# A change to a kernel

A Trainium2 kernel in raw Bass. Each change is traced through the code before it is run; then its result is given, and at the end why.

## The inputs

The reference program's inputs, by name, type and shape:

~~~text
x: float32 [32, 32, 128]
cond_1024: float32 [32, 128]
mask_BxSxSx11_ik0: int32 [32, 32, 32, 11]
L1_cond_Wc: float32 [128, 768]
L1_cond_bc: float32 [768]
L1_cond_Wq: float32 [128, 128]
L1_cond_bq: float32 [128]
L1_cond_Wk: float32 [128, 128]
L1_cond_bk: float32 [128]
L1_cond_Wv: float32 [128, 128]
L1_cond_bv: float32 [128]
L1_cond_Wo: float32 [128, 128]
L1_cond_bo: float32 [128]
L1_cond_W1: float32 [128, 512]
L1_cond_b1: float32 [512]
L1_cond_W2: float32 [512, 128]
L1_cond_b2: float32 [128]
L2_cond_W_self: float32 [128, 256]
L2_cond_b_self: float32 [128]
L2_cond_w_bias: float32 [11]
L2_cond_b_bias: float32 []
L2_cond_Wq: float32 [2, 128, 128]
L2_cond_bq: float32 [2, 128]
L2_cond_Wk: float32 [2, 128, 128]
L2_cond_bk: float32 [2, 128]
L2_cond_Wout: float32 [2, 16, 8, 128]
L2_cond_bout: float32 [2, 128]
L3_cond_norm1_w: float32 [128]
L3_cond_film1_w: float32 [128, 256]
L3_cond_film1_b: float32 [256]
L3_cond_q_w: float32 [128, 128]
L3_cond_q_b: float32 [128]
L3_cond_k_w: float32 [128, 128]
L3_cond_k_b: float32 [128]
L3_cond_v_w: float32 [128, 128]
L3_cond_v_b: float32 [128]
L3_cond_proj_w: float32 [128, 128]
L3_cond_proj_b: float32 [128]
L3_cond_norm2_w: float32 [128]
L3_cond_film2_w: float32 [128, 256]
L3_cond_film2_b: float32 [256]
L3_cond_mlp_w1: float32 [128, 512]
L3_cond_mlp_b1: float32 [512]
L3_cond_mlp_w2: float32 [512, 128]
L3_cond_mlp_b2: float32 [128]
~~~

## The kernel

This version passes the check below. Parts that the changes do not touch are left out, as marked.

~~~python
from contextlib import ExitStack
import numpy as np
import concourse.bass as bass
# ... lines 4 to 9 stand in the diff
B, S, D = 32, 32, 128
P = 128
BT = P // S
NT = B // BT
NC = 2
T = NT // NC
CB = T * BT
CW = T * P
NH, DH = 16, 8
J, R = 4, 4
MLP = 4
NONGT = 20
NL = 11
VW = R * DH + R
NEG = -9000000000000000.0
LN_EPS, RMS_EPS = 1e-5, 1e-6
# ... lines 26 to 38 stand in the diff
for _name, _n in (("bc", 6), ("bq1", 1), ("bk1", 1), ("bv1", 1), ("bo1", 1), ("b11", 4), ("b21", 1),
                  ("bself", 1), ("bq2", 2), ("bk2", 2), ("n1w", 1), ("f1b", 2), ("bq3", 1), ("bk3", 1),
                  ("bv3", 1), ("n2w", 1), ("f2b", 2), ("b13", 4), ("b23", 1)):
    COLS[_name] = (sum(n for _, n in COLS.values()), _n)
NCOL = sum(n for _, n in COLS.values())
def _places(parts):
    at, out = 0, {}
# ... lines 46 to 53 left out
CAT, CN = _places((("ident", P), ("sel", NT * B), ("rmask", R)))
def build(nc, x, cond, condT, adj, cols, w1, w2, w3, consts, selT_d, rows, wb, out):
    ctx = ExitStack()
    with ctx:
        def sb(name, shape, dt=F32):
            return ctx.enter_context(nc.sbuf_tensor(name, shape, dt))
        def sem(name):
            return ctx.enter_context(nc.semaphore(name))
        def sems(name):
            return [sem(f"{name}{c}") for c in range(NC)]
        def per_chunk(name, shape, dt=F32):
            return [sb(f"{name}{c}", shape, dt) for c in range(NC)]
        bank = [[ctx.enter_context(nc.psum_tensor(f"bank{c}_{i}", [P, CW], F32)) for i in range(4)]
                for c in range(NC)]
        cst = sb("cst", [P, CN])
        ident = cst[:, CAT["ident"]:CAT["ident"] + P]
        sel = cst[:, CAT["sel"]:CAT["sel"] + NT * B].rearrange("p (t b) -> p t b", t=NT)
        rmask = cst[:, CAT["rmask"]:CAT["rmask"] + R]
        selT = sb("selT", [B, NT * P])
        col = sb("col", [P, NCOL])
# ... lines 74 to 80 stand in the diff
        adjs = sb("adjs", [P, NT, S * NL], I32)
        edges = sb("edges", [P, NT, S])
        ebias = sb("ebias", [P, NT, S])
        score = sb("score", [B, D])
        iscore = sb("iscore", [B, D])
        rclip = sb("rclip", [B, D])
        lnr = sb("lnr", [B, D])
        rzero = sb("rzero", [B, D])
        logk = sb("logk", [B, D])
        work = sb("work", [B, D])
        top8 = sb("top8", [B, 8])
        selsc = sb("selsc", [B, D])
# ... lines 93 to 105 stand in the diff
        bvp = sb("bvp", [P, D])
        bv3b = sb("bv3b", [P, P])
        bout = sb("bout", [P, D])
        xin = per_chunk("xin", [P, T, D])
        xres = per_chunk("xres", [P, T, D])
        st = per_chunk("st", [P, T, 6])
        mv = per_chunk("mv", [P, T, 2])
        var = per_chunk("var", [P, T])
        rstd = per_chunk("rstd", [P, T])
# ... lines 115 to 121 stand in the diff
        pr = per_chunk("pr", [P, J, T, R, S])
        pr2 = per_chunk("pr2", [P, J, T, R, S])
        mx = per_chunk("mx", [P, J, T * R])
        pT = [kx[0][c][:, :, :, :].rearrange("p (j b) r k -> p j (b r k)", j=J) for c in range(NC)]
        rs = per_chunk("rs", [P, 2, T * 2 * R])
        y = [per_chunk(f"y{a}_", [P, T, 2, 2, R * DH]) for a in range(2)]
        yT = [xn[c][:, :, :].rearrange("p t d -> p (t d)") for c in range(NC)]
# ... lines 129 to 135 stand in the diff
        sm3 = per_chunk("sm3", [P, T])
        p3 = per_chunk("p3", [P, T, BT, S])
        v3 = vS[0]
        ld_x = sems("ld_x")
        ld_cond, ld_const, ld_selT, ld_cols, ld_w1, ld_w2, ld_w3, ld_adj = (sem(n) for n in (
# ... lines 141 to 158 stand in the diff
             "selft_mm", "rel_done", "sc3_mm", "mx3_done", "sub3", "exp3", "sum3", "nrm3",
             "pt3_done", "y3_mm", "stored"))
        def colof(name, i=0):
            at = COLS[name][0] + i
            return col[:, at:at + 1]
        def keys_of(a):
# ... lines 165 to 170 stand in the diff
        def _(sp):
            xv = x.rearrange("(t p) d -> p t d", p=P)
            sp.dma_start(cst[:, :], consts).then_inc(ld_const, 16)
            for c in CH:
                sp.dma_start(xin[c][:, :, :], xv[:, T * c:T * c + T, :]).then_inc(ld_x[c], 16)
            sp.dma_start(selT[:, :], selT_d).then_inc(ld_selT, 16)
            sp.dma_start(w1s[:, :], w1).then_inc(ld_w1, 16)
            sp.dma_start(w3s[:, :], w3).then_inc(ld_w3, 16)
            sp.dma_start(adjs[:, :, :], adj.rearrange("(t p) e -> p t e", p=P)).then_inc(ld_adj, 16)
            sp.dma_start(wbb[:, :], wb.partition_broadcast(P)).then_inc(ld_adj, 16)
            sp.dma_start(rowb[:, :, :].rearrange("p a d -> p (a d)"),
                         rows.partition_broadcast(P)).then_inc(ld_w3, 16)
            sp.dma_start(w2s[:, :], w2).then_inc(ld_w2, 16)
            ov = out.rearrange("(t p) d -> p t d", p=P)
            for c in CH:
                sp.wait_ge(x_ready[c], 6)
                sp.dma_start(ov[:, T * c:T * c + T, :], xres[c][:, :, :]).then_inc(stored[c], 16)
            for c in CH:
                sp.wait_ge(stored[c], 16)
# ... lines 190 to 195 stand in the diff
                pool.wait_ge(pool_chain, steps[0])
            for c in CH:
                for a in range(2):
                    chain(pool.memset(vb[a][c][:, :, :, :, :], 0.0))
                    chain(pool.memset(pr2[c][:, :, :, :, NONGT:], 0.0) if a == 0
# ... lines 201 to 210 stand in the diff
            pool.tensor_scalar(bqs[:, 3:4], colof("bq3"), D ** -0.5, None, ALU.mult).then_inc(bqs_done, 1)
            def inverse_root(n, c):
                pool.wait_ge(aggr[c], n + 1)
                if n < 2:
                    chain(pool.tensor_scalar(var[c][:, :], mv[c][:, :, 1], LN_EPS, None, ALU.add))
                else:
                    chain(pool.tensor_tensor(var[c][:, :], mv[c][:, :, 0], mv[c][:, :, 0], ALU.mult))
# ... lines 218 to 233 stand in the diff
                    f0 = y[0][c][:, :, :, :, :].rearrange("p t h j d -> p (t h j d)")
                    f1 = y[1][c][:, :, :, :, :].rearrange("p t h j d -> p (t h j d)")
                    pool.tensor_tensor(f0, f0, f1, ALU.add).then_inc(ysum[c], 1)
# ... lines 237 to 239 left out
        def _(act):
# ... lines 241 to 246 left out
            act.activation(expc[:, :], condc[:, :], ACT.Exp, scale=-1.0).then_inc(negexp, 1)
            def evac_qkv(a, c):
                i, n = buf(a), a
                sc = (1.0 / DH, DH ** -0.5, DH ** -0.5, D ** -0.5)[a]
                act.wait_ge(qkv_mm[c], 3 * n + 1)
# ... lines 252 to 265 stand in the diff
                    act.wait_ge(sub_done[c], 4 * a + j + 1)
                    v = w[c][:, j, :, :, 0:kn].rearrange("p t r k -> p (t r) k")
                    act.activation(v, v, ACT.Exp).then_inc(exp_done[c], 1)
            def evac_weights(a, c):
                for j in range(J):
                    act.wait_ge(pt_mm[c], 4 * a + j + 1)
                    act.activation(pT[c][:, j, :], bank[c][j][:, :], ACT.Copy).then_inc(pt_in[c], 1)
            def gelus(m, c):
                name = ("b11", "b13")[m]
                for i in range(MLP):
                    act.wait_ge(up_mm[c], MLP * m + i + 1)
                    act.activation(hid[c][:, i, :], bank[c][(i + 1) % 4][:, :], ACT.Gelu,
                                   bias=colof(name, i)).then_inc(gelu_done[c], 1)
            act.wait_ge(bqs_done, 1)
            def stage(name, c):
# ... lines 281 to 286 left out
                elif name == "yt0":
                    act.wait_ge(yt_mm[c], 1)
                    act.activation(yT[c], bank[c][2][:, :], ACT.Identity, bias=colof("bv1"))\
                        .then_inc(yt_in[c], 1)
                elif name in ("up0", "up1"):
                    gelus(int(name[-1]), c)
                elif name == "x1t":
                    act.wait_ge(x1t_mm[c], 1)
                    act.activation(xm[c][:, :], bank[c][0][:, :], ACT.Copy).then_inc(x1t_in[c], 1)
                elif name == "self":
                    act.wait_ge(self_mm[c], 1)
                    act.activation(xm[c][:, :], bank[c][2][:, :], ACT.Identity, bias=colof("bself"))\
                        .then_inc(self_in[c], 1)
# ... lines 300 to 309 stand in the diff
        def _(dve):
            count = [0]
            def chain(ins):
                count[0] += 1
                ins.then_inc(l0_chain, 1)
                dve.wait_ge(l0_chain, count[0])
            def edge_bias(c):
# ... lines 317 to 320 left out
                dve.tensor_tensor(wlab[c], lab, wbb[:, 0:NL].unsqueeze(1).to_broadcast([P, T * S, NL]), ALU.mult)
                chain(dve.tensor_reduce(e, lab, AX.X, ALU.add))
                dve.tensor_reduce(eb, wlab[c], AX.X, ALU.add)
                chain(dve.tensor_scalar(e, e, 0.0, NEG, ALU.is_le, ALU.mult))
# ... lines 325 to 334 stand in the diff
            dve.tensor_tensor(siluc[:, :], expc[:, :], condc[:, :], ALU.mult).then_inc(silu_done, 1)
            dve.wait_ge(ld_cols, 16)
            dve.tensor_copy(bv3b[:, :], colof("bv3").to_broadcast([P, P])).then_inc(bias_done, 1)
            dve.wait_ge(score_mm, 1)
            dve.tensor_scalar(score[:, :], bank[0][0][0:B, 0:D], 1.0 / S, None, ALU.mult).then_inc(score_in, 1)
# ... lines 340 to 345 left out
            for i in range(TOPK // 8):
                src = logk if i == 0 else work
# ... lines 348 to 351 left out
            dve.tensor_reduce(sums[:, 0:1], score[:, :], AX.X, ALU.add)
            chain(dve.scalar_tensor_tensor(out=selsc[:, :], in0=logk[:, :], scalar=thr, in1=score[:, :],
                                           op0=ALU.is_ge, op1=ALU.mult))
            dve.scalar_tensor_tensor(out=cmask[:, :], in0=logk[:, :], scalar=thr, in1=keepc[:, :],
                                     op0=ALU.is_ge, op1=ALU.mult)
# ... lines 357 to 363 stand in the diff
                    last = dve.bn_stats(st[c][:, t, :], xres[c][:, t, :])
                last.then_inc(stats[c], 1)
                dve.wait_ge(stats[c], n + 1)
                for t in range(T):
                    last = dve.bn_aggr(mv[c][:, t, :], st[c][:, t, :])
                last.then_inc(aggr[c], 1)
            def apply_norm(n, c):
                dve.wait_ge(rstd_done[c], n + 1)
                for t in range(T):
                    if n < 2:
                        last = dve.tensor_scalar(xn[c][:, t, :], xres[c][:, t, :], mv[c][:, t, 0:1],
                                                 rstd[c][:, t:t + 1], ALU.subtract, ALU.mult)
                    else:
                        last = dve.tensor_scalar(xn[c][:, t, :], xres[c][:, t, :], rstd[c][:, t:t + 1],
                                                 None, ALU.mult)
                last.then_inc(xn_done[c], 1)
            def modulate(n, c):
                scale, shift = ((mods[:, 1, :], mods[:, 0, :]), (mods[:, 4, :], mods[:, 3, :]),
                                (films[:, 0, :], films[:, 1, :]), (films[:, 2, :], films[:, 3, :]))[n]
                mine = slice(CB * c, CB * c + CB)
                xv = xm[c][:, :].rearrange("p (b s) -> p b s", s=S)
                dve.wait_ge(xt_done[c], n + 1)
                dve.tensor_tensor(xv, bank[c][0][:, :].rearrange("p (b s) -> p b s", s=S),
                                  scale[:, mine].unsqueeze(2).to_broadcast([P, CB, S]), ALU.mult)\
                    .then_inc(mod_half[c], 1)
# ... lines 389 to 410 stand in the diff
                    return bank[c][j][:, 0:T * R * kn].rearrange("p (g k) -> p g k", k=kn)
                def wgt(j):
                    return w[c][:, j, :, :, 0:kn].rearrange("p t r k -> p (t r) k")
                def bias(j):
                    dve.wait_ge(logits[c], 4 * a + j + 1)
                    eb = edgeb[c][:, a - 1, :, 0:kn].unsqueeze(2).to_broadcast([P, T, R, kn])
                    dve.tensor_tensor(w[c][:, j, :, :, 0:kn],
                                      bank[c][j][:, 0:T * R * kn].rearrange("p (t r k) -> p t r k", t=T, r=R),
                                      eb, ALU.add).then_inc(biased[c], 1)
                def largest(j):
                    if a == 0:
                        dve.wait_ge(logits[c], 4 * a + j + 1)
                    else:
                        dve.wait_ge(biased[c], 4 * (a - 1) + j + 1)
                    dve.tensor_reduce(mx[c][:, j, :], psum(j) if a == 0 else wgt(j), AX.X, ALU.max)\
                        .then_inc(max_done[c], 1)
                def less(j):
                    dve.wait_ge(max_done[c], 4 * a + j + 1)
                    dve.tensor_tensor(wgt(j), psum(j) if a == 0 else wgt(j),
                                      mx[c][:, j, :].unsqueeze(2).to_broadcast([P, T * R, kn]),
                                      ALU.subtract).then_inc(sub_done[c], 1)
                for j in range(J + 2):
                    if a > 0 and j < J:
                        bias(j)
                    if 1 <= j <= J:
# ... lines 436 to 443 stand in the diff
                    pv = bank[c][h][:, 0:T * 2 * VW].rearrange("p (g w) -> p g w", w=VW)
                    dve.wait_ge(pv_mm[c], n)
                    dve.reciprocal(rs[c][:, h, :].rearrange("p (g r) -> p g r", r=R),
                                   pv[:, :, R * DH:VW]).then_inc(rs_done[c], 1)
                    dve.wait_ge(rs_done[c], n)
                    yv = y[buf(a)][c][:, :, h, :, :].rearrange("p t j (r d) -> p t j r d", d=DH)
                    rv = rs[c][:, h, :].rearrange("p (t j r o) -> p t j r o", t=T, j=2, o=1)\
                        .to_broadcast([P, T, 2, R, DH])
                    dve.tensor_tensor(yv, pv[:, :, 0:R * DH].rearrange("p (t j) (r d) -> p t j r d", t=T, d=DH),
                                      rv, ALU.mult).then_inc(y_done[c], 1)
            def gate(m, c):
                src, name, k = ((bank[c][3], "bo1", 2), (bank[c][1], "b21", 5))[m]
                dve.wait_ge((wo_mm, down_mm)[m][c], 1)
# ... lines 457 to 461 left out
            def residual(n, src, done, at, c):
                dve.wait_ge(done[c], at)
                dve.tensor_tensor(xres[c][:, :, :], src[c].rearrange("p (t d) -> p t d", d=D),
                                  xres[c][:, :, :], ALU.add).then_inc(x_ready[c], 1)
            bank_of = [[bank[c][i][:, :] for c in CH] for i in range(4)]
            dve.wait_ge(mods_mm, 1)
            dve.wait_ge(ld_cols, 16)
            for k in range(6):
                last = dve.tensor_scalar(mods[:, k, :], bank[1][0][:, B * k:B * k + B], colof("bc", k),
                                         1.0 if k in (1, 4) else 0.0, ALU.add, ALU.add)
            for k in range(4):
                b = colof(("f1b", "f2b")[k // 2], k % 2)
                src = bank[1][0][:, B * (6 + k):B * (6 + k) + B]
                last = dve.tensor_scalar(films[:, k, :], src, b, 1.0 if k % 2 == 0 else 0.0, ALU.add, ALU.add)
            chain(last)
            dve.tensor_scalar(films[:, 0, :], films[:, 0, :], colof("n1w"), None, ALU.mult)
            dve.tensor_scalar(films[:, 2, :], films[:, 2, :], colof("n2w"), None, ALU.mult)\
                .then_inc(mods_done, 1)
            dve.wait_ge(mods_done, 1)
            for c in CH:
# ... lines 482 to 493 stand in the diff
                dve.tensor_reduce(mx3[c][:, :], sc, AX.X, ALU.max).then_inc(mx3_done[c], 1)
                dve.wait_ge(mx3_done[c], 1)
                dve.tensor_tensor(s3[c][:, :, :], sc, mx3[c][:, :].unsqueeze(2).to_broadcast([P, T, S]),
                                  ALU.subtract).then_inc(sub3[c], 1)
                dve.wait_ge(exp3[c], 1)
                dve.tensor_reduce(sm3[c][:, :], s3[c][:, :, :], AX.X, ALU.add).then_inc(sum3[c], 1)
# ... lines 500 to 506 left out
                for b4 in range(BT):
                    rows4 = slice(S * b4, S * b4 + S)
                    last = dve.transpose(p3[c][rows4, :, b4, :], s3[c][rows4, :, :])
                last.then_inc(pt3_done[c], 1)
            def stage(name, c):
                if name in ("stats0", "stats1", "stats2", "stats3"):
                    normalise(int(name[-1]), c)
# ... lines 514 to 522 stand in the diff
                    outputs(int(name[-1]), c)
                elif name == "wo0":
                    gate(0, c)
# ... lines 526 to 531 stand in the diff
                    gate(1, c)
                elif name == "res1":
# ... lines 534 to 541 stand in the diff
                    dve.wait_ge(ysum[c], 2)
                    dve.tensor_tensor(xn[c][:, :, :].rearrange("p t d -> p (t d)"), bank[c][2][:, :],
                                      y[0][c][:, :, :, :, :].rearrange("p t h j d -> p (t h j d)"),
                                      ALU.add).then_inc(rel_done[c], 1)
                    dve.wait_ge(rel_done[c], 1)
                    dve.scalar_tensor_tensor(out=xres[c][:, :, :], in0=xn[c][:, :, :], scalar=0.0,
                                             in1=xres[c][:, :, :], op0=ALU.max, op1=ALU.add)\
                        .then_inc(x_ready[c], 1)
                elif name == "qkv3":
                    dve.wait_ge(qkv_mm[c], 12)
                    dve.tensor_tensor(v3[c][:, :, :], bank[c][3][:, :].rearrange("p (t d) -> p t d", d=D),
                                      bvp[:, :].unsqueeze(1).to_broadcast([P, T, D]), ALU.add)\
                        .then_inc(v_in[c], 1)
                elif name == "score3":
# ... lines 556 to 564 stand in the diff
        def _(pe):
            def w1of(name, i=0, n=D):
                return w1s[:, W1AT[name] + i * D:W1AT[name] + i * D + n]
# ... lines 568 to 571 left out
            def turn(dst, src, c):
                for t in range(T):
                    last = pe.transpose(dst[:, P * t:P * t + P], src(t), ident)
                return last
            pe.wait_ge(ld_const, 16)
            for t in range(NT):
                if t % T == 0:
                    pe.wait_ge(ld_x[t // T], 16)
                last = pe.matmul(bank[0][0][0:B, 0:D], sel[:, t, :], xin[t // T][:, t % T, :],
                                 start=(t == 0), stop=(t == NT - 1))
            last.then_inc(score_mm, 1)
# ... lines 583 to 586 left out
            pe.wait_ge(ld_w3, 32)
            for k in range(4):
                last = pe.matmul(bank[1][0][:, B * (6 + k):B * (7 + k)], w3of(("film1", "film2")[k // 2], k % 2),
# ... lines 590 to 600 stand in the diff
            pe.matmul(bank[0][2][:, 0:D], w3of("wvT"), w3of("wp"), start=True, stop=True)
            pe.matmul(bank[0][2][0:B, D:2 * D], condc[:, :], w2of("wsq"), start=True, stop=True)
            pe.wait_ge(bias_done, 1)
            pe.matmul(bank[0][2][:, 2 * D:3 * D], bv3b[:, :], w3of("wp"), start=True, stop=True)\
                .then_inc(l3w_mm, 1)
            def xn_turn(n, c):
                pe.wait_ge(xn_done[c], n + 1)
                turn(bank[c][0], lambda t: xn[c][:, t, :], c).then_inc(xt_done[c], 1)
            def qkv(a, c):
# ... lines 610 to 615 stand in the diff
                    if a == 2:
                        pe.wait_ge(q_in[c], a)
# ... lines 618 to 624 stand in the diff
                    pe.wait_ge(k_in[c], a)
                pe.matmul(bank[c][2][:, 0:CB * kn], wk,
                          src[:, :].rearrange("p (b s) -> p b s", s=S)[:, :, 0:kn],
                          start=True, stop=True).then_inc(qkv_mm[c], 1)
                if a == 2:
                    pe.wait_ge(v_in[c], a)
                for t in range(T):
                    last = pe.matmul(bank[c][3][:, P * t:P * t + P], src[:, P * t:P * t + P], wv,
                                     start=True, stop=True)
# ... lines 634 to 640 stand in the diff
                    pe.wait_ge(q_in[c], 3)
                    pe.wait_ge(k_in[c], 3)
                    pe.wait_ge(v_in[c], 3)
                if a == 2:
                    pe.wait_ge(y_done[c], 4)
                for j in range(J):
                    rows4 = slice(S * j, S * j + S)
                    for t in range(T):
                        for b4 in range(BT):
                            b = BT * t + b4
                            last = pe.matmul(
# ... lines 652 to 654 left out
                    last.then_inc(logits[c], 1)
            def turn_weights(a, c):
                w = pr if a == 0 else pr2
                for j in range(J):
                    pe.wait_ge(exp_done[c], 4 * a + j + 1)
# ... lines 660 to 666 stand in the diff
                        for g in range(2):
                            for b4 in range(BT):
                                j = 2 * h + g
                                at = VW * (2 * t + g)
                                last = pe.matmul(
# ... lines 672 to 674 left out
                    last.then_inc(pv_mm[c], 1)
            def mlp(m, c):
                w = (w1of, w3of)[m]
                pe.wait_ge(xm_done[c], (2, 4)[m])
                for i in range(MLP):
                    pe.matmul(bank[c][(i + 1) % 4][:, :], w("w1", i), xm[c][:, :], start=True, stop=True)\
# ... lines 681 to 690 stand in the diff
                    xn_turn(int(name[-1]), c)
                elif name in ("qkv0", "qkv1", "qkv2", "qkv3"):
                    qkv(int(name[-1]), c)
                elif name in ("soft0", "soft1", "soft2"):
# ... lines 695 to 704 left out
                elif name == "wo0":
                    pe.wait_ge(yt_in[c], 1)
                    pe.matmul(bank[c][3][:, :], w1of("wo"), yT[c], start=True, stop=True)\
                        .then_inc(wo_mm[c], 1)
                elif name in ("res0", "res1"):
                    pe.wait_ge(gate_done[c], 1 + int(name[-1]))
                    turn(bank[c][0], lambda t: xm[c][:, P * t:P * t + P], c).then_inc(gt_mm[c], 1)
                elif name in ("up0", "up1"):
                    mlp(int(name[-1]), c)
                elif name in ("down0", "down1"):
                    mlp_down(int(name[-1]), c)
                elif name == "x1t":
                    pe.wait_ge(x_ready[c], 3)
# ... lines 718 to 729 stand in the diff
                    turn(bank[c][2], lambda t: xm[c][:, P * t:P * t + P], c).then_inc(selft_mm[c], 1)
                elif name == "score3":
                    pe.wait_ge(q_in[c], 4)
                    pe.wait_ge(k_in[c], 4)
                    for t in range(T):
# ... lines 735 to 741 stand in the diff
                    pe.wait_ge(pt3_done[c], 1)
                    pe.wait_ge(v_in[c], 4)
                    for t in range(T):
                        last = pe.matmul(bank[c][1][:, P * t:P * t + P],
# ... lines 746 to 754 stand in the diff
    def n(name):
        return np.asarray(a[name])
    def split(w):
        return np.concatenate([w[i:i + D] for i in range(0, w.shape[0], D)], axis=1)
    def cat(*parts):
        return np.ascontiguousarray(np.concatenate(parts, axis=1))
# ... lines 761 to 769 left out
    w2 = cat(wself[:, :D].T, wself[:, D:].T, wq2[0].T, wq2[1].T, wk2[0].T, wk2[1].T, wout[0].T, wout[1].T)
    w3 = cat(n("L3_cond_film1_w"), n("L3_cond_q_w"), n("L3_cond_k_w"), n("L3_cond_v_w").T,
             n("L3_cond_proj_w"), n("L3_cond_film2_w"), n("L3_cond_mlp_w1"), split(n("L3_cond_mlp_w2")))
    ident = np.eye(P, dtype=np.float32)
    member = np.zeros((B, NT * P), np.float32)
    for b in range(B):
        member[b, S * b:S * b + S] = 1.0
    sel = np.concatenate([member[:, P * t:P * t + P].T for t in range(NT)], axis=1)
# ... lines 778 to 784 stand in the diff
        "x": n("x").reshape(B * S, D), "cond": cond, "condT": np.ascontiguousarray(cond.T),
        "adj": n("mask_BxSxSx11_ik0").reshape(B * S, S * NL), "cols": cols, "w1": w1, "w2": w2, "w3": w3,
        "consts": cat(ident, sel, rmask), "selT_d": member, "rows": rows, "wb": wb,
    }
def kernel(**inputs):
# ... lines 790 to 797 left out
    done = run_bass_kernel_spmd(nc, [{f"in_{k}": v for k, v in arrays.items()}], core_ids=[0])
    return done.results[0]["out"].reshape(B, S, D)
~~~

## The check

Each version is built for the chip and then run in the instruction-level simulator with its race detector on. The run must end, and the outputs must be finite and agree with the reference within bounds. A version can fail by a data race, a semaphore race, a deadlock, NaN or inf, wrong values, a read of memory that it has not written, or a refusal by the build. The simulator fills memory that was never written with NaN and refuses most reads of bytes that still belong to an earlier tile.

## Change 1, to the kernel above

~~~diff
--- before.py
+++ after.py
@@ -4,6 +4,7 @@
 from concourse import mybir
 F32 = mybir.dt.float32
 I32 = mybir.dt.int32
+BF16 = mybir.dt.bfloat16
 ALU = mybir.AluOpType
 ACT = mybir.ActivationFunctionType
 AX = mybir.AxisListType
@@ -26,13 +27,14 @@
 LN_MIN = 2.0 ** -64
 LOG_TINY, LOG_HUGE = -103.97, 88.8
 KEEP = 0.9
+PARTS = 3
 TOPK = D // 2
 ORDER = ("stats0", "apply0", "mod0", "qkv0", "soft0", "turn0", "values0", "yt0", "wo0", "res0",
          "stats1", "apply1", "mod1", "up0", "down0", "res1",
          "x1t", "rowsum", "self", "qkv1", "qkv2", "soft1", "turn1", "values1",
          "soft2", "turn2", "values2", "rel",
          "stats2", "apply2", "mod2", "qkv3", "score3", "y3",
-         "stats3", "apply3", "mod3", "up1", "down1", "res3")
+         "stats3", "apply3", "mod3", "up1", "down1")
 def schedule():
     return [(name, c) for name in ORDER for c in range(NC)]
 COLS = {}
@@ -74,7 +76,7 @@
         w1s = sb("w1s", [P, W1N])
         w2s = sb("w2s", [P, W2N])
         w3s = sb("w3s", [P, W3N])
-        rowb = sb("rowb", [P, 3, D])
+        rowb = sb("rowb", [P, 4, D])
         wbb = sb("wbb", [P, NL + 1])
         condr = sb("condr", [B, D])
         condc = sb("condc", [P, B])
@@ -93,13 +95,18 @@
         sums = sb("sums", [B, 4])
         keepc = sb("keepc", [B, D])
         cmask = sb("cmask", [B, D])
+        selTb = sb("selTb", [PARTS * B, NT * P], BF16)
+        cmaskb = sb("cmaskb", [PARTS * B, D], BF16)
+        qselfb = sb("qselfb", [PARTS * B, D], BF16)
+        rest = sb("rest", [B, 4, D])
         negc = sb("negc", [P, B])
         expc = sb("expc", [P, B])
         siluc = sb("siluc", [P, B])
         mods = sb("mods", [P, 6, B])
         films = sb("films", [P, 4, B])
         bqs = sb("bqs", [P, 4])
-        ones32 = sb("ones32", [P, B])
+        ones96 = sb("ones96", [P, PARTS * B])
+        kbias = sb("kbias", [P, 3, R])
         half = sb("half", [P, T])
         qself = sb("qself", [B, D])
         wvp = sb("wvp", [P, D])
@@ -115,7 +122,7 @@
         xn = per_chunk("xn", [P, T, D])
         xm = per_chunk("xm", [P, CW])
         qT = [per_chunk(f"qT{a}_", [P, CW]) for a in range(2)]
-        kT = [per_chunk(f"kT{a}_", [P, CW]) for a in range(2)]
+        kT = per_chunk("kT", [P, CW])
         vS = [per_chunk(f"vS{a}_", [P, T, D]) for a in range(2)]
         kx = [per_chunk("kx0_", [P, CB, R, S]), per_chunk("kx1_", [P, CB, R, NONGT])]
         vb = [per_chunk(f"vb{a}_", [P, T, BT, J, VW]) for a in range(2)]
@@ -129,7 +136,7 @@
         wlab = [kx[0][c][:, :, :, :].rearrange("p b r k -> p (b r k)")[:, 0:T * S * NL]
                 .rearrange("p (g l) -> p g l", l=NL) for c in range(NC)]
         hid = [pr[c][:, :, :, :, :].rearrange("p i t r k -> p i (t r k)") for c in range(NC)]
-        zsel = [xin[c][0:B, :, :].rearrange("p t d -> p (t d)") for c in range(NC)]
+        zsel = per_chunk("zsel", [PARTS * B, CW], BF16)
         edgeb = per_chunk("edgeb", [P, 2, T, S])
         s3 = per_chunk("s3", [P, T, S])
         mx3 = per_chunk("mx3", [P, T])
@@ -141,18 +148,18 @@
             "ld_cond", "ld_const", "ld_selT", "ld_cols", "ld_w1", "ld_w2", "ld_w3", "ld_adj"))
         (const_set, score_mm, score_in, clip_set, ln_done, keys_done, l0_chain, mask_done, negexp,
          silu_chain, silu_done, mods_mm, mods_done, pool_chain, l3w_mm, l3w_done,
-         qself_mm, qself_done, bqs_done, films_mm, bias_done) = (sem(n) for n in (
+         qself_mm, qself_done, bqs_done, films_mm, bias_done, part_done) = (sem(n) for n in (
              "const_set", "score_mm", "score_in", "clip_set", "ln_done", "keys_done", "l0_chain",
              "mask_done", "negexp", "silu_chain", "silu_done", "mods_mm", "mods_done", "pool_chain",
              "l3w_mm", "l3w_done", "qself_mm", "qself_done", "bqs_done", "films_mm",
-             "bias_done"))
+             "bias_done", "part_done"))
         (mask_mm, x_ready, stats, aggr, rstd_done, xn_done, xt_done, mod_half, xm_done, qkv_mm, q_in,
-         k_in, v_in, kx_done, vb_done, logits, biased, max_done, sub_done, exp_done, pt_mm, pt_in,
+         k_in, v_in, vb_done, vb_pool, b2_added, logits, biased, max_done, sub_done, exp_done, pt_mm, pt_in,
          pv_mm, rs_done, y_done, yt_mm, yt_in, wo_mm, gate_done, gt_mm, up_mm, gelu_done, down_mm,
          x1t_mm, x1t_in, rowsum_mm, z_done, self_mm, self_in, eb_done, ysum, selft_mm, rel_done,
          sc3_mm, mx3_done, sub3, exp3, sum3, nrm3, pt3_done, y3_mm, stored) = (sems(n) for n in (
              "mask_mm", "x_ready", "stats", "aggr", "rstd_done", "xn_done", "xt_done", "mod_half",
-             "xm_done", "qkv_mm", "q_in", "k_in", "v_in", "kx_done", "vb_done", "logits", "biased",
+             "xm_done", "qkv_mm", "q_in", "k_in", "v_in", "vb_done", "vb_pool", "b2_added", "logits", "biased",
              "max_done", "sub_done", "exp_done", "pt_mm", "pt_in", "pv_mm", "rs_done", "y_done",
              "yt_mm", "yt_in", "wo_mm", "gate_done", "gt_mm", "up_mm", "gelu_done", "down_mm",
              "x1t_mm", "x1t_in", "rowsum_mm", "z_done", "self_mm", "self_in", "eb_done", "ysum",
@@ -165,6 +172,11 @@
             return S if a == 0 else NONGT
         def buf(a):
             return 0 if a in (0, 1) else 1
+        def expand_values(eng, a, c, b4, r):
+            src = vS[buf(a)][c][S * b4:S * b4 + S, :, :].rearrange("p t (j d) -> p t j d", j=J)
+            return eng.tensor_copy(vb[buf(a)][c][S * r:S * r + S, :, b4, :, DH * r:DH * r + DH],
+                                   src[:, :, :, DH * r:DH * r + DH])
+        DVE_B4, POOL_B4 = (0, 1), (2, 3)
         CH = range(NC)
         block = ctx.enter_context(nc.Block())
         @block.sync
@@ -190,6 +202,7 @@
         @block.gpsimd
         def _(pool):
             steps = [0]
+            copies = [0] * NC
             def chain(ins):
                 steps[0] += 1
                 ins.then_inc(pool_chain, 1)
@@ -201,10 +214,13 @@
                           else pool.memset(p3[c][:, :, :, :], 0.0))
                     for r in range(R):
                         chain(pool.memset(vb[a][c][S * r:S * r + S, :, :, :, R * DH + r], 1.0))
-            chain(pool.memset(ones32[:, :], 1.0))
+            chain(pool.memset(ones96[:, :], 1.0))
             pool.memset(half[:, :], -0.5).then_inc(const_set, 1)
             pool.wait_ge(const_set, 1)
             pool.wait_ge(ld_cols, 16)
+            pool.wait_ge(ld_const, 16)
+            for a, kb in enumerate((colof("bk1"), colof("bk2", 0), colof("bk2", 1))):
+                pool.tensor_scalar(kbias[:, a, :], rmask, kb, None, ALU.mult)
             pool.tensor_scalar(bqs[:, 0:1], colof("bq1"), 1.0 / DH, None, ALU.mult)
             pool.tensor_scalar(bqs[:, 1:2], colof("bq2", 0), DH ** -0.5, None, ALU.mult)
             pool.tensor_scalar(bqs[:, 2:3], colof("bq2", 1), DH ** -0.5, None, ALU.mult)
@@ -218,16 +234,31 @@
                     chain(pool.tensor_tensor(var[c][:, :], var[c][:, :], mv[c][:, :, 1], ALU.add))
                     chain(pool.tensor_scalar(var[c][:, :], var[c][:, :], RMS_EPS, None, ALU.add))
                 pool.tensor_tensor(rstd[c][:, :], var[c][:, :], half[:, :], ALU.pow).then_inc(rstd_done[c], 1)
+                pool.wait_ge(rstd_done[c], n + 1)
             pool.wait_ge(ld_w3, 32)
             chain(pool.tensor_tensor(bout[:, :], rowb[:, 0, :], rowb[:, 1, :], ALU.add))
             def stage(name, c):
                 if name in ("stats0", "stats1", "stats2", "stats3"):
                     inverse_root(int(name[-1]), c)
+                elif name in ("soft0", "soft1", "soft2"):
+                    pool.wait_ge(v_in[c], int(name[-1]) + 1)
+                    for b4 in POOL_B4:
+                        for r in range(R):
+                            done = expand_values(pool, int(name[-1]), c, b4, r)
+                            done.then_inc(vb_pool[c], 1)
+                            copies[c] += 1
+                            pool.wait_ge(vb_pool[c], copies[c])
+                elif name == "mod3":
+                    pool.wait_ge(xn_done[c], 4)
+                    pool.tensor_tensor(xres[c][:, :, :], xres[c][:, :, :],
+                                       rowb[:, 3, :].unsqueeze(1).to_broadcast([P, T, D]), ALU.add)\
+                        .then_inc(b2_added[c], 1)
                 elif name == "values1":
                     pool.wait_ge(y_done[c], 4)
                     v0 = y[0][c][:, :, :, :, :].rearrange("p t h j d -> p t (h j d)")
                     bb = bout[:, :].unsqueeze(1).to_broadcast([P, T, D])
                     pool.tensor_tensor(v0, v0, bb, ALU.add).then_inc(ysum[c], 1)
+                    pool.wait_ge(ysum[c], 1)
                 elif name == "values2":
                     pool.wait_ge(y_done[c], 6)
                     pool.wait_ge(ysum[c], 1)
@@ -252,14 +283,16 @@
                 act.activation(qT[i][c][:, :], bank[c][1][:, :], ACT.Identity,
                                bias=bqs[:, a:a + 1], scale=sc).then_inc(q_in[c], 1)
                 act.wait_ge(qkv_mm[c], 3 * n + 2)
-                kb = (colof("bk1"), colof("bk2", 0), colof("bk2", 1), colof("bk3"))[a]
-                kw = CB * (S if a in (0, 3) else NONGT)
-                act.activation(kT[i][c][:, 0:kw], bank[c][2][:, 0:kw], ACT.Identity,
-                               bias=kb).then_inc(k_in[c], 1)
-                if a < 3:
-                    act.wait_ge(qkv_mm[c], 3 * n + 3)
-                    act.activation(vS[i][c][:, :, :].rearrange("p t d -> p (t d)"), bank[c][3][:, :],
-                                   ACT.Copy).then_inc(v_in[c], 1)
+                if a == 3:
+                    act.activation(kT[c][:, :], bank[c][2][:, :], ACT.Identity, bias=colof("bk3"))\
+                        .then_inc(k_in[c], 1)
+                    return
+                kn = keys_of(a)
+                for r in range(R):
+                    last = act.activation(kx[i][c][:, :, r, 0:kn],
+                                          bank[c][2][:, 0:CB * kn].rearrange("p (b k) -> p b k", k=kn),
+                                          ACT.Identity, bias=kbias[:, a, r:r + 1], scale=rmask[:, r:r + 1])
+                last.then_inc(k_in[c], 1)
             def exponentials(a, c):
                 w, kn = (pr if a == 0 else pr2), keys_of(a)
                 for j in range(J):
@@ -300,10 +333,6 @@
                 elif name == "score3":
                     act.wait_ge(sub3[c], 1)
                     act.activation(s3[c][:, :, :], s3[c][:, :, :], ACT.Exp).then_inc(exp3[c], 1)
-                elif name == "down1":
-                    act.wait_ge(down_mm[c], 2)
-                    act.activation(yT[c], bank[c][1][:, :], ACT.Identity, bias=colof("b23"))\
-                        .then_inc(yt_in[c], 1)
             for name, c in schedule():
                 stage(name, c)
         @block.vector
@@ -325,10 +354,21 @@
                 chain(dve.tensor_scalar(eb, eb, wbb[:, NL:NL + 1], None, ALU.add))
                 chain(dve.tensor_tensor(edgeb[c][:, 0, :, :], edges[:, tc, :], ebias[:, tc, :], ALU.add))
                 dve.transpose(edgeb[c][:, 1, :, :], edgeb[c][:, 0, :, :]).then_inc(eb_done[c], 1)
+            def split(dst, src, k, done):
+                left = src
+                for i in range(PARTS - 1):
+                    chain(dve.tensor_copy(dst[B * i:B * i + B, :], left))
+                    chain(dve.tensor_copy(rest[:, k + 1, :], dst[B * i:B * i + B, :]))
+                    chain(dve.tensor_tensor(rest[:, k, :], left, rest[:, k + 1, :], ALU.subtract))
+                    left = rest[:, k, :]
+                dve.tensor_copy(dst[B * (PARTS - 1):B * PARTS, :], left).then_inc(done, 1)
             dve.wait_ge(ld_cond, 32)
             dve.tensor_scalar(rclip[:, :], condr[:, :], LN_MIN, None, ALU.max).then_inc(clip_set, 1)
             dve.tensor_scalar(rzero[:, :], condr[:, :], LN_MIN, -1e30, ALU.is_lt, ALU.mult)
             dve.tensor_scalar(keepc[:, :], condr[:, :], KEEP, None, ALU.is_lt)
+            dve.wait_ge(ld_selT, 16)
+            for i in range(PARTS):
+                dve.tensor_copy(selTb[B * i:B * i + B, :], selT[:, :])
             dve.wait_ge(negexp, 1)
             chain(dve.tensor_scalar(expc[:, :], expc[:, :], 1.0, None, ALU.add))
             chain(dve.reciprocal(expc[:, :], expc[:, :]))
@@ -357,7 +397,8 @@
             chain(dve.tensor_reduce(sums[:, 1:2], selsc[:, :], AX.X, ALU.add))
             chain(dve.reciprocal(sums[:, 2:3], sums[:, 1:2]))
             chain(dve.tensor_tensor(sums[:, 3:4], sums[:, 0:1], sums[:, 2:3], ALU.mult))
-            dve.tensor_scalar(cmask[:, :], cmask[:, :], sums[:, 3:4], None, ALU.mult).then_inc(mask_done, 1)
+            chain(dve.tensor_scalar(cmask[:, :], cmask[:, :], sums[:, 3:4], None, ALU.mult))
+            split(cmaskb, cmask[:, :], 0, mask_done)
             def normalise(n, c):
                 dve.wait_ge(x_ready[c], (1, 2, 4, 5)[n])
                 for t in range(T):
@@ -389,22 +430,10 @@
                 dve.wait_ge(mod_half[c], n + 1)
                 dve.tensor_tensor(xv, xv, shift[:, mine].unsqueeze(2).to_broadcast([P, CB, S]), ALU.add)\
                     .then_inc(xm_done[c], 1)
-            def expand_keys(a, c):
-                i, kn = buf(a), keys_of(a)
-                dve.wait_ge(k_in[c], a + 1)
-                for r in range(R):
-                    last = dve.tensor_scalar(kx[i][c][:, :, r, 0:kn],
-                                             kT[i][c][:, 0:CB * kn].rearrange("p (b k) -> p b k", k=kn),
-                                             rmask[:, r:r + 1], None, ALU.mult)
-                last.then_inc(kx_done[c], 1)
-            def expand_values(a, c, b4):
-                i = buf(a)
-                dve.wait_ge(v_in[c], a + 1)
-                for r in range(R):
-                    src = vS[i][c][S * b4:S * b4 + S, :, :].rearrange("p t (j d) -> p t j d", j=J)
-                    last = dve.tensor_copy(vb[i][c][S * r:S * r + S, :, b4, :, DH * r:DH * r + DH],
-                                           src[:, :, :, DH * r:DH * r + DH])
-                last.then_inc(vb_done[c], 1)
+            def evac_values(a, c):
+                dve.wait_ge(qkv_mm[c], 3 * a + 3)
+                dve.tensor_copy(vS[buf(a)][c][:, :, :].rearrange("p t d -> p (t d)"), bank[c][3][:, :])\
+                    .then_inc(v_in[c], 1)
             def subtract_max(a, c):
                 w, kn = (pr if a == 0 else pr2), keys_of(a)
                 def psum(j):
@@ -436,8 +465,11 @@
                         largest(j - 1)
                     if j >= 2:
                         less(j - 2)
-                    if j < BT:
-                        expand_values(a, c, j)
+                    if j in DVE_B4:
+                        dve.wait_ge(v_in[c], a + 1)
+                        for r in range(R):
+                            last = expand_values(dve, a, c, j, r)
+                        last.then_inc(vb_done[c], 1)
             def outputs(a, c):
                 for h in range(2):
                     n = 2 * a + h + 1
@@ -482,12 +514,14 @@
                 dve.wait_ge(mask_mm[c], 1)
                 dve.tensor_tensor(xres[c][:, :, :], bank[c][3][:, :].rearrange("p (t d) -> p t d", d=D),
                                   xin[c][:, :, :], ALU.mult).then_inc(x_ready[c], 1)
-            dve.wait_ge(l3w_mm, 1)
-            dve.tensor_copy(wvp[:, :], bank[0][2][:, 0:D])
-            dve.tensor_copy(qself[:, :], bank[0][2][0:B, D:2 * D])
-            dve.wait_ge(ld_w3, 32)
-            dve.tensor_tensor(bvp[:, :], bank[0][2][:, 2 * D:3 * D], rowb[:, 2, :], ALU.add)\
-                .then_inc(l3w_done, 1)
+            def small_weights():
+                dve.wait_ge(l3w_mm, 1)
+                dve.tensor_copy(wvp[:, :], bank[0][2][:, 0:D])
+                dve.tensor_copy(qself[:, :], bank[0][2][0:B, D:2 * D])
+                dve.wait_ge(ld_w3, 32)
+                dve.tensor_tensor(bvp[:, :], bank[0][2][:, 2 * D:3 * D], rowb[:, 2, :], ALU.add)\
+                    .then_inc(l3w_done, 1)
+                dve.wait_ge(l3w_done, 1)
             def score3(c):
                 sc = bank[c][0][:, 0:T * S].rearrange("p (t k) -> p t k", k=S)
                 dve.wait_ge(sc3_mm[c], 1)
@@ -514,9 +548,11 @@
                 elif name in ("apply0", "apply1", "apply2", "apply3"):
                     apply_norm(int(name[-1]), c)
                 elif name in ("mod0", "mod1", "mod2", "mod3"):
+                    if (name, c) == ("mod0", 0):
+                        small_weights()
                     modulate(int(name[-1]), c)
                 elif name in ("qkv0", "qkv1", "qkv2"):
-                    expand_keys(int(name[-1]), c)
+                    evac_values(int(name[-1]), c)
                 elif name in ("soft0", "soft1", "soft2"):
                     subtract_max(int(name[-1]), c)
                 elif name in ("values0", "values1", "values2"):
@@ -526,6 +562,8 @@
                 elif name == "res0":
                     residual(1, bank_of[0], gt_mm, 1, c)
                 elif name == "up0":
+                    if c == 0:
+                        split(qselfb, qself[:, :], 2, part_done)
                     dve.wait_ge(ld_adj, 32)
                     edge_bias(c)
                 elif name == "down0":
@@ -534,8 +572,8 @@
                     residual(2, bank_of[0], gt_mm, 2, c)
                 elif name == "rowsum":
                     dve.wait_ge(rowsum_mm[c], 1)
-                    dve.scalar_tensor_tensor(out=zsel[c], in0=bank[c][1][0:B, :], scalar=0.0,
-                                             in1=selT[:, CW * c:CW * c + CW], op0=ALU.not_equal,
+                    dve.scalar_tensor_tensor(out=zsel[c][:, :], in0=bank[c][1][0:PARTS * B, :], scalar=0.0,
+                                             in1=selTb[:, CW * c:CW * c + CW], op0=ALU.not_equal,
                                              op1=ALU.mult).then_inc(z_done[c], 1)
                 elif name == "rel":
                     dve.wait_ge(selft_mm[c], 1)
@@ -556,9 +594,9 @@
                     score3(c)
                 elif name == "y3":
                     residual(4, bank_of[1], y3_mm, 1, c)
-                elif name == "res3":
-                    residual(5, bank_of[0], gt_mm, 3, c)
-            dve.wait_ge(l3w_done, 1)
+                elif name == "down1":
+                    dve.wait_ge(b2_added[c], 1)
+                    residual(5, bank_of[1], down_mm, 2, c)
             for name, c in schedule():
                 stage(name, c)
         @block.tensor
@@ -590,11 +628,10 @@
                                  condc[:, :], start=True, stop=True)
             last.then_inc(mods_mm, 1)
             pe.wait_ge(mask_done, 1)
-            pe.wait_ge(ld_selT, 16)
             for c in CH:
                 for t in range(T):
                     g = T * c + t
-                    last = pe.matmul(bank[c][3][:, P * t:P * t + P], selT[:, P * g:P * g + P], cmask[:, :],
+                    last = pe.matmul(bank[c][3][:, P * t:P * t + P], selTb[:, P * g:P * g + P], cmaskb[:, :],
                                      start=True, stop=True)
                 last.then_inc(mask_mm[c], 1)
             pe.wait_ge(ld_w2, 16)
@@ -610,6 +647,7 @@
                 if a == 0:
                     src, wq, wk, wv = xm[c], w1of("wq"), w1of("wk"), w1of("wv")
                     pe.wait_ge(xm_done[c], 1)
+                    pe.wait_ge(l3w_done, 1)
                 elif a < 3:
                     src, wq, wk, wv = xm[c], w2of("wq", a - 1), w2of("wk", a - 1), w2of("wv", a - 1)
                     pe.wait_ge(self_in[c], 1)
@@ -618,7 +656,6 @@
                 else:
                     src, wq, wk, wv = xm[c], w3of("wq"), w3of("wk"), wvp[:, :]
                     pe.wait_ge(xm_done[c], 3)
-                    pe.wait_ge(l3w_done, 1)
                 pe.matmul(bank[c][1][:, :], wq, src[:, :], start=True, stop=True).then_inc(qkv_mm[c], 1)
                 kn = S if a in (0, 3) else NONGT
                 if a == 2:
@@ -634,7 +671,7 @@
                 last.then_inc(qkv_mm[c], 1)
             def scores(a, c):
                 i, kn = buf(a), keys_of(a)
-                pe.wait_ge(kx_done[c], a + 1)
+                pe.wait_ge(k_in[c], a + 1)
                 pe.wait_ge(q_in[c], a + 1)
                 pe.wait_ge(v_in[c], a + 1)
                 if a == 1:
@@ -660,7 +697,8 @@
                     turn(bank[c][j], lambda t: w[c][:, j, t, :, :].rearrange("p r k -> p (r k)"), c)\
                         .then_inc(pt_mm[c], 1)
             def values(a, c):
-                pe.wait_ge(vb_done[c], BT * (a + 1))
+                pe.wait_ge(vb_done[c], len(DVE_B4) * (a + 1))
+                pe.wait_ge(vb_pool[c], len(POOL_B4) * R * (a + 1))
                 for h in range(2):
                     pe.wait_ge(pt_in[c], 4 * a + 2 * h + 2)
                     for t in range(T):
@@ -681,10 +719,17 @@
                         .then_inc(up_mm[c], 1)
             def mlp_down(m, c):
                 w = (w1of, w3of)[m]
-                for i in range(MLP):
-                    pe.wait_ge(gelu_done[c], MLP * m + i + 1)
-                    last = pe.matmul(bank[c][1][:, :], w("w2", i), hid[c][:, i, :],
-                                     start=(i == 0), stop=(i == MLP - 1))
+                if m == 0:
+                    for i in range(MLP):
+                        pe.wait_ge(gelu_done[c], MLP * m + i + 1)
+                        last = pe.matmul(bank[c][1][:, :], w("w2", i), hid[c][:, i, :],
+                                         start=(i == 0), stop=(i == MLP - 1))
+                else:
+                    pe.wait_ge(gelu_done[c], MLP * (m + 1))
+                    for t in range(T):
+                        for i in range(MLP):
+                            last = pe.matmul(bank[c][1][:, P * t:P * t + P], hid[c][:, i, P * t:P * t + P],
+                                             w("w2", i), start=(i == 0), stop=(i == MLP - 1))
                 last.then_inc(down_mm[c], 1)
             def stage(name, c):
                 if name in ("apply0", "apply1", "apply2", "apply3"):
@@ -718,12 +763,13 @@
                     turn(bank[c][0], lambda t: xres[c][:, t, :], c).then_inc(x1t_mm[c], 1)
                 elif name == "rowsum":
                     pe.wait_ge(x1t_in[c], 1)
-                    pe.matmul(bank[c][1][0:B, :], ones32[:, :], xm[c][:, :], start=True, stop=True)\
+                    pe.matmul(bank[c][1][0:PARTS * B, :], ones96[:, :], xm[c][:, :], start=True, stop=True)\
                         .then_inc(rowsum_mm[c], 1)
                     pe.matmul(bank[c][2][:, :], w2of("wsv"), xm[c][:, :], start=True, stop=False)
                 elif name == "self":
                     pe.wait_ge(z_done[c], 1)
-                    pe.matmul(bank[c][2][:, :], qself[:, :], zsel[c], start=False, stop=True)\
+                    pe.wait_ge(part_done, 1)
+                    pe.matmul(bank[c][2][:, :], qselfb[:, :], zsel[c][:, :], start=False, stop=True)\
                         .then_inc(self_mm[c], 1)
                 elif name == "rel":
                     pe.wait_ge(pt_in[c], 12)
@@ -735,7 +781,7 @@
                         for b4 in range(BT):
                             at = S * (BT * t + b4)
                             last = pe.matmul(bank[c][0][S * b4:S * b4 + S, S * t:S * t + S],
-                                             qT[1][c][:, at:at + S], kT[1][c][:, at:at + S],
+                                             qT[1][c][:, at:at + S], kT[c][:, at:at + S],
                                              start=True, stop=True)
                     last.then_inc(sc3_mm[c], 1)
                 elif name == "y3":
@@ -746,9 +792,6 @@
                                          p3[c][:, t, :, :].rearrange("p b k -> p (b k)"), v3[c][:, t, :],
                                          start=True, stop=True)
                     last.then_inc(y3_mm[c], 1)
-                elif name == "res3":
-                    pe.wait_ge(yt_in[c], 2)
-                    turn(bank[c][0], lambda t: yT[c][:, P * t:P * t + P], c).then_inc(gt_mm[c], 1)
             for name, c in schedule():
                 stage(name, c)
 def _layout(a):
@@ -778,7 +821,7 @@
     rmask = np.zeros((P, R), np.float32)
     for p in range(P):
         rmask[p, p % (R * DH) // DH] = 1.0
-    rows = np.concatenate([n("L2_cond_bout").reshape(-1), n("L3_cond_proj_b")])
+    rows = np.concatenate([n("L2_cond_bout").reshape(-1), n("L3_cond_proj_b"), n("L3_cond_mlp_b2")])
     wb = np.concatenate([n("L2_cond_w_bias"), n("L2_cond_b_bias").reshape(1)])
     cond = n("cond_1024")
     return {
~~~

### Trace

1. Hunks in order (T=4, CB=16, CW=512, VW=36).
- `BF16`, `PARTS = 3`; `res3` leaves `ORDER`.
- `rowb` gets 4 rows. New: `selTb`, `cmaskb`, `qselfb`, `rest`, `ones96`, `kbias`.
- One `kT` per chunk; `zsel` becomes its own bf16 tile.
- Semaphores: `part_done`, `vb_pool`, `b2_added` added, `kx_done` removed.
- Shared `expand_values`: DVE takes b4 0,1, Pool b4 2,3.
- Pool: `kbias`, self-waits, copies into `vb`, `xres += rowb[:, 3]`.
- ACT writes `kx` from bank 2; its value copy and `down1` are removed.
- DVE: `split`, `selTb`, `evac_values` (bank 3), `small_weights` moved to `mod0`, `rowsum` on 96 partitions, new `down1`.
- PE: bf16 mask matmuls, `l3w_done` wait moved to qkv0, changed waits in `scores` and `values`, token-major `mlp_down`, `qselfb`, `res3` removed.
- Host: `rows` gains `L3_cond_mlp_b2`.

2. SBUF bytes per partition. Per chunk: xin, xres 4096; st, mv, var, rstd 160; xn, xm 4096; qT 4096; kT 2048; vS 4096; kx 8192+5120; vb 2×9216; pr, pr2 16384; mx, rs 512; y 4096; zsel, edgeb, s3 2560; mx3, sm3 32; p3 2048. Sum 75,968, twice 151,936. Shared: cst 1552, selT 4096, col 136, w2s 4096, w3s 8192, rowb 2048, wbb 48, condr, condc 640, adjs 11,264, edges, ebias 2048, ten [B,D] tiles 5120, top8, sums 48, selTb 2048, cmaskb, qselfb 512, rest 2048, negc, expc, siluc 384, mods, films, bqs 1296, ones96, kbias, half 448, five 512 B tiles 2560: 48,584. `W1N` is left out; the 18 blocks in use give 9216. Total 209,736. The Trainium skill, "SBUF — State Buffer", gives about 208 KiB (212,992 B) usable. Roughly 3.2 KiB remains before alignment padding.

3. Who writes `kbias` before ACT reads it? Pool waits `ld_cols` and `ld_const`, writes three slices, and its later `bqs[:, 3:4]` write increments `bqs_done`. ACT has `act.wait_ge(bqs_done, 1)` before its stages, which also covers `rmask` as scale. Value: k·rmask + kb·rmask equals the old (k+kb)·rmask.

4. `kx[0]` aliases `pT` and `wlab`. Does ACT's write at a=1 (`buf(1)=0`) meet them? It waits `qkv_mm` ≥5. PE reaches that after `values(0)` read `pT`, and after `z_done`, which DVE raises after `edge_bias`, whose `wlab` reduce is followed by chained waits. a=2 writes `kx[1]`, untouched before. `k_in` runs 1,2,3,4; `scores` waits a+1 and score3 waits 4. Bank 2 is overwritten at a=2 only after `k_in` ≥2. a=3 fills `kT` with 16·32=512 columns.

5. `v_in` now comes from DVE: `qkv_mm` ≥3,6,9 give 1,2,3, and qkv3 gives 4. All increments come from one engine. Bank 3 is rewritten at a=2 after `pe.wait_ge(v_in[c], a)`, and by scores after `v_in` ≥1 or ≥3. ACT reads banks 1 and 2 while DVE reads bank 3, so the banks differ. `vS[0]` is rewritten at a=1 and as `v3`; Pool's reads of it end at `vb_pool` 8 and 16, which PE awaits in `values` before the later qkv matmuls.

6. `vb` counts. DVE increments `vb_done` at j=0,1: 2,4,6, against `len(DVE_B4) * (a + 1)`. Pool increments 8 per stage: 8,16,24, against `len(POOL_B4) * R * (a + 1)`. The regions differ in b4, so the bytes are disjoint. `vb[0]` is rewritten in soft1 after `v_in` ≥2, which follows `values(0)` through `qkv_mm` 6. Pool's order (soft1, values1, soft2, values2) forms no cycle: values1 needs `y_done` 4, which needs only soft1's copies.

7. Pool copy legality. Both operands are SBUF. b4=2, r=0 reads partitions 64–95 and writes 0–31; b4=3, r=3 stays on 96–127. The Trainium skill, "GPSIMD Engine Reference", says each core works on its own 16 partitions in ordinary ops and that consecutive Pool instructions are no barrier between cores. The ordering half is closed: `pool.wait_ge(vb_pool[c], copies[c])` follows each copy, and new waits follow `rstd` and the first `ysum` write. Whether the build accepts the shifted output is not stated, so this stays open.

8. `split`. Trip 0: dst[0:32]=bf16(src), rest[k+1]=that value, rest[k]=src−rest[k+1]. Trip 1: dst[32:64], then rest[k] reduced in place. Last: dst[64:96]. Every step is chained, and both `tensor_tensor` inputs start at partition 0. k=0 and k=2 use slices 0–3 of 4. `selTb` repeats 0/1 values three times, so the K=96 matmul sums the three parts to about 24 bits. PE's dropped `ld_selT` wait is replaced by DVE's wait, the copies, then `mask_done`.

9. `small_weights`. DVE waits `l3w_mm`, which PE raises before any stage and which needs only `mask_done`, `ld_w2`, `bias_done`, all raised before `mod0`. qkv0 overwrites bank[0][2] only after `pe.wait_ge(l3w_done, 1)`. `qself` is read in up0, after `dve.wait_ge(l3w_done, 1)`; qkv3's use of `wvp` is later on PE.

10. rowsum and self. `ones96` gives 96 output partitions in bank 1. DVE reads one PSUM and one SBUF input on partitions 0–95 and writes 0/1 exactly in bf16. The bank 2 group opens with the fp32 `wsv` matmul and closes with `qselfb`×`zsel` after `z_done` and `part_done`; accumulation stays in fp32 PSUM. No `start=True` touches bank 2 between them.

11. down1. t=0 runs i=0..3 into columns 0–127, t=3 into 384–511. Each `start` clears the bank's bits, not its data (the Trainium skill, "PSUM — Partial Sum Buffer"), and each group ends before the next opens, so finished sums survive. `gelu_done` ≥8 covers ACT's read of bank 1 and all `hid` writes. Output is [token, d], matching `residual`. Pool adds `rowb[:, 3]` after `xn_done` 4, the last read of `xres`; `rows` is 2D+D+D=4D, loaded under `ld_w3` 32. DVE waits `b2_added` and `down_mm` 2. `x_ready`: mask 1, res0 2, res1 3, rel 4, y3 5, down1 6, meeting the store's wait. The removed waits (`yt_in` 2, `gt_mm` 3) leave with their producers.

12. Weighing. No unordered access, count mismatch or cycle was found, and space fits with about 3 KiB spare. The riskiest new access is Pool's partition-shifted copy from `vS` into `vb`, ordered by `pool.wait_ge(v_in[c], ...)` and `pe.wait_ge(vb_pool[c], ...)`. A build refusal of that copy, of the bf16 outputs or on padding is possible but not shown. The forecast is a pass.

Verdict before the run: it passes the check (chance of passing: 66 in 100).

### Result

The version passed the check.

## Why change 1 passed

A near version failed with a data race:

~~~text
RaceCondition: Serialization hazard (Pool instruction with Q7 core 0 reading SBUF partitions 64-79 then Pool instruction with Q7 core 4 reading SBUF partitions 64-79): the earlier instruction is Pool instruction #75 and engine Pool is only synchronized with Pool instructions through #71 when the current instruction issues; two Q7 cores both reading, or both writing, the same 16 SBUF partitions at the same time can corrupt data and hang the Pool engine (seen on trn2 hardware). Make the Pool engine wait for the earlier instruction's completion before it issues the current one.
Earlier instruction:
[cut]
~~~

From that version to this one (the hunks that bear on the fault; 2 others are left out):

~~~diff
--- before.py
+++ after.py
@@ -173,10 +173,8 @@
         def buf(a):
             return 0 if a in (0, 1) else 1
-        def expand_values(eng, a, c, b4):
-            for r in range(R):
-                src = vS[buf(a)][c][S * b4:S * b4 + S, :, :].rearrange("p t (j d) -> p t j d", j=J)
-                last = eng.tensor_copy(vb[buf(a)][c][S * r:S * r + S, :, b4, :, DH * r:DH * r + DH],
-                                       src[:, :, :, DH * r:DH * r + DH])
-            return last
+        def expand_values(eng, a, c, b4, r):
+            src = vS[buf(a)][c][S * b4:S * b4 + S, :, :].rearrange("p t (j d) -> p t j d", j=J)
+            return eng.tensor_copy(vb[buf(a)][c][S * r:S * r + S, :, b4, :, DH * r:DH * r + DH],
+                                   src[:, :, :, DH * r:DH * r + DH])
         DVE_B4, POOL_B4 = (0, 1), (2, 3)
         CH = range(NC)
@@ -205,4 +203,5 @@
         def _(pool):
             steps = [0]
+            copies = [0] * NC
             def chain(ins):
                 steps[0] += 1
@@ -244,6 +244,9 @@
                     pool.wait_ge(v_in[c], int(name[-1]) + 1)
                     for b4 in POOL_B4:
-                        last = expand_values(pool, int(name[-1]), c, b4)
-                    last.then_inc(vb_pool[c], 1)
+                        for r in range(R):
+                            done = expand_values(pool, int(name[-1]), c, b4, r)
+                            done.then_inc(vb_pool[c], 1)
+                            copies[c] += 1
+                            pool.wait_ge(vb_pool[c], copies[c])
                 elif name == "mod3":
                     pool.wait_ge(xn_done[c], 4)
@@ -256,4 +259,5 @@
                     bb = bout[:, :].unsqueeze(1).to_broadcast([P, T, D])
                     pool.tensor_tensor(v0, v0, bb, ALU.add).then_inc(ysum[c], 1)
+                    pool.wait_ge(ysum[c], 1)
                 elif name == "values2":
                     pool.wait_ge(y_done[c], 6)
@@ -693,5 +699,5 @@
             def values(a, c):
                 pe.wait_ge(vb_done[c], len(DVE_B4) * (a + 1))
-                pe.wait_ge(vb_pool[c], a + 1)
+                pe.wait_ge(vb_pool[c], len(POOL_B4) * R * (a + 1))
                 for h in range(2):
                     pe.wait_ge(pt_in[c], 4 * a + 2 * h + 2)
~~~

The riskiest place is Pool's copies in `expand_values`, whose source starts at partition `S * b4` (64 or 96). The rule comes from the message: two Q7 cores must not both read, or both write, the same 16 partitions at once, whatever the bytes. Cores count from the operand's start, so a b4=2 copy has core 0 on partitions 64–79, while a 128-partition instruction has core 4 there.

In the near version the eight copies ran with no Pool wait. The message does not name the pair. The earlier one is a b4=2 copy, the only printed Pool read that starts at partition 64. It is likely a copy of soft1 for chunk 1, then chunk 0's `pool.tensor_tensor(v0, v0, bb, ALU.add)`. That add's wait, `y_done[c]` at 4, covers chunk 0's copies only. This fits synchronisation through #71, with #75 as the fourth b4=2 copy after it.

Here `pool.wait_ge(vb_pool[c], copies[c])` completes each copy before the next Pool instruction issues, and PE's wait is rescaled to 8, 16, 24. `pool.wait_ge(ysum[c], 1)` covers the reverse order, the add followed by soft2's copies; removing it alone was not run. In the earlier kernel every Pool read started at partition 0 and the offset memsets were chained. The hazard is real on trn2; no chip run is shown.

The trace in hindsight. Step 7 decided it: it quoted `pool.wait_ge(vb_pool[c], copies[c])`, but as a general ordering point. It never reached the hazard of two cores reading the same partitions. Step 12 credited the waits on `v_in` and PE's `vb_pool`; the near version had both in some form and still failed.

Step 9 is false in "needs only `mask_done`, `ld_w2`, `bias_done`": PE first waits on `ld_const`, `ld_x` and `ld_w3` too, plus left-out lines. No harm follows. Step 8 overstates "Every step is chained": the last copy of `split` only increments `done`, which PE awaits before it reads the tile.

Step 2's sums recount correctly (75,968; 48,584; 209,736), but `W1N`, `W2N` and `W3N` are not printed, so 9216, 4096 and 8192 were inferred. The pass settles that the build accepts the shifted copy, the bf16 outputs and the space.

To carry over. When a change gives Pool an instruction whose operand starts at a partition other than 0, work out which Q7 core touches each 16 partitions in it and in the Pool instructions before and after it, those of the other chunk included. Where different cores read, or write, the same partitions, check that Pool is ordered behind the earlier instruction's completion, even if the bytes differ.
